# First hand-synchronised kernel for the whole layer: layernorm and rotary attention with persistent memory, then a recurrent gated FFN scan, pipelined over 32 sequences on five engines

A Trainium2 kernel in raw Bass, reviewed for correctness before it was run.

## The reference

~~~python
import numpy as np
import jax
import jax.numpy as jnp
def _softmax(x, axis=-1):
    return jax.nn.softmax(x, axis=axis)
def _gelu(x):
    return jax.nn.gelu(x, approximate=True)
def _silu(x):
    return jax.nn.silu(x)
def _sigmoid(x):
    return jax.nn.sigmoid(x)
def _layernorm(x, axis=-1, eps=1e-05):
    m = jnp.mean(x, axis=axis, keepdims=True)
    v = jnp.var(x, axis=axis, keepdims=True)
    return (x - m) / jnp.sqrt(v + eps)
def _scatter_add(tgt, idx, src, axis=0):
    return tgt.at[idx].add(src)
def _segment_sum(src, seg, n):
    return jax.ops.segment_sum(src, seg, n)
kernel_name = 'mk_seq_preln_d1_jaxref_r8_d2fe36'
def setup_inputs(seed: int=0):
    np.random.seed(seed)
    _w = jnp.asarray
    def _L0_attn_setup():
        import jax, jax.numpy as jnp
        import numpy as np
        EPS = float(np.finfo(np.float32).eps)
        THETA = 10000.0
        def rms_norm(x, weight):
            var = jnp.mean(jnp.square(x), axis=-1, keepdims=True)
            return x * jax.lax.rsqrt(var + EPS) * weight
        def rotate_half(x):
            x1 = x[..., ::2]
            x2 = x[..., 1::2]
            return jnp.stack((-x2, x1), axis=-1).reshape(x.shape)
        def apply_rope(t):
            d = t.shape[-1]
            n = t.shape[-2]
            inv_freq = 1.0 / THETA ** (jnp.arange(0, d, 2, dtype=jnp.float32) / d)
            freqs = jnp.arange(n, dtype=jnp.float32)[:, None] * inv_freq[None, :]
            freqs = jnp.repeat(freqs, 2, axis=-1)
            cos = jnp.cos(freqs).astype(t.dtype)
            sin = jnp.sin(freqs).astype(t.dtype)
            return t * cos + rotate_half(t) * sin
        key = jax.random.key(seed)
        k1, k2, k3, k4 = jax.random.split(key, 4)
        b, n, dim = (4, 256, 128)
        heads, dim_head, n_pm = (16, 64, 4)
        dim_inner = heads * dim_head
        return {'x': jax.random.normal(k1, (b, n, dim), dtype=jnp.float32), 'norm_weight': jnp.ones((dim,), dtype=jnp.float32), 'w_qkv': jax.random.normal(k2, (3 * dim_inner, dim), dtype=jnp.float32) * dim ** (-0.5), 'w_out': jax.random.normal(k3, (dim, dim_inner), dtype=jnp.float32) * dim_inner ** (-0.5), 'persist_mem': jax.random.normal(k4, (heads, n_pm, dim_head), dtype=jnp.float32)}
    _L0_attn_in = _L0_attn_setup()
    def _L0_ffn_setup():
        import jax, jax.numpy as jnp
        import numpy as np
        from jax import lax
        T, B, I, M, O = (32, 64, 128, 128, 128)
        def _xavier(key, shape):
            fan_out, fan_in = shape
            limit = float(np.sqrt(6.0 / (fan_in + fan_out)))
            return jax.random.uniform(key, shape, jnp.float32, -limit, limit)
        key = jax.random.key(seed)
        ks = jax.random.split(key, 9)
        x = jax.random.normal(ks[0], (T, B, I), jnp.float32)
        return {'x': x, 'wf': _xavier(ks[1], (M, I)), 'uf': _xavier(ks[2], (M, M)), 'bf': jnp.zeros((M,), jnp.float32), 'wi': _xavier(ks[3], (M, I)), 'ui': _xavier(ks[4], (M, M)), 'bi': jnp.zeros((M,), jnp.float32), 'wc': _xavier(ks[5], (M, I)), 'uc': _xavier(ks[6], (M, M)), 'bc': jnp.zeros((M,), jnp.float32), 'wo': _xavier(ks[7], (O, I)), 'uo': _xavier(ks[8], (O, M)), 'bo': jnp.zeros((O,), jnp.float32), 'in_c': jnp.zeros((M,), jnp.float32)}
    _L0_ffn_in = _L0_ffn_setup()
    _d = {'L0_attn_x': _L0_attn_in['x'], 'L0_attn_norm_weight': _L0_attn_in['norm_weight'], 'L0_attn_w_qkv': _L0_attn_in['w_qkv'], 'L0_attn_w_out': _L0_attn_in['w_out'], 'L0_attn_persist_mem': _L0_attn_in['persist_mem'], 'L0_ffn_wf': _L0_ffn_in['wf'], 'L0_ffn_uf': _L0_ffn_in['uf'], 'L0_ffn_bf': _L0_ffn_in['bf'], 'L0_ffn_wi': _L0_ffn_in['wi'], 'L0_ffn_ui': _L0_ffn_in['ui'], 'L0_ffn_bi': _L0_ffn_in['bi'], 'L0_ffn_wc': _L0_ffn_in['wc'], 'L0_ffn_uc': _L0_ffn_in['uc'], 'L0_ffn_bc': _L0_ffn_in['bc'], 'L0_ffn_wo': _L0_ffn_in['wo'], 'L0_ffn_uo': _L0_ffn_in['uo'], 'L0_ffn_bo': _L0_ffn_in['bo'], 'L0_ffn_in_c': _L0_ffn_in['in_c']}
    _x0 = _d['L0_attn_x']
    _d['L0_attn_x'] = jax.random.normal(jax.random.fold_in(jax.random.key(seed), 1), (32, 256, 128), dtype=_x0.dtype)
    del _x0
    return _d
def reference(L0_attn_x, L0_attn_norm_weight, L0_attn_w_qkv, L0_attn_w_out, L0_attn_persist_mem, L0_ffn_wf, L0_ffn_uf, L0_ffn_bf, L0_ffn_wi, L0_ffn_ui, L0_ffn_bi, L0_ffn_wc, L0_ffn_uc, L0_ffn_bc, L0_ffn_wo, L0_ffn_uo, L0_ffn_bo, L0_ffn_in_c):
    def _L0_attn_ref(x, norm_weight, w_qkv, w_out, persist_mem):
        import jax, jax.numpy as jnp
        import numpy as np
        EPS = float(np.finfo(np.float32).eps)
        THETA = 10000.0
        def rms_norm(x, weight):
            var = jnp.mean(jnp.square(x), axis=-1, keepdims=True)
            return x * jax.lax.rsqrt(var + EPS) * weight
        def rotate_half(x):
            x1 = x[..., ::2]
            x2 = x[..., 1::2]
            return jnp.stack((-x2, x1), axis=-1).reshape(x.shape)
        def apply_rope(t):
            d = t.shape[-1]
            n = t.shape[-2]
            inv_freq = 1.0 / THETA ** (jnp.arange(0, d, 2, dtype=jnp.float32) / d)
            freqs = jnp.arange(n, dtype=jnp.float32)[:, None] * inv_freq[None, :]
            freqs = jnp.repeat(freqs, 2, axis=-1)
            cos = jnp.cos(freqs).astype(t.dtype)
            sin = jnp.sin(freqs).astype(t.dtype)
            return t * cos + rotate_half(t) * sin
        b, n, _ = x.shape
        heads, n_pm, dim_head = persist_mem.shape
        h = rms_norm(x, norm_weight)
        qkv = h @ w_qkv.T
        q, k, v = jnp.split(qkv, 3, axis=-1)
        def split_heads(t):
            return t.reshape(b, n, heads, dim_head).transpose(0, 2, 1, 3)
        q, k, v = (split_heads(q), split_heads(k), split_heads(v))
        q = apply_rope(q)
        k = apply_rope(k)
        pm = jnp.broadcast_to(persist_mem[None], (b, heads, n_pm, dim_head))
        k = jnp.concatenate([pm, k], axis=2)
        v = jnp.concatenate([pm, v], axis=2)
        kv_len = k.shape[2]
        scale = dim_head ** (-0.5)
        scores = jnp.einsum('bhid,bhjd->bhij', q, k) * scale
        i = jnp.arange(n)[:, None]
        j = jnp.arange(kv_len)[None, :]
        causal = j <= i + (kv_len - n)
        scores = jnp.where(causal, scores, jnp.finfo(scores.dtype).min)
        attn = jax.nn.softmax(scores, axis=-1)
        out = jnp.einsum('bhij,bhjd->bhid', attn, v)
        out = out.transpose(0, 2, 1, 3).reshape(b, n, heads * dim_head)
        return out @ w_out.T
    def _L0_ffn_ref(x, wf, uf, bf, wi, ui, bi, wc, uc, bc, wo, uo, bo, in_c):
        import jax, jax.numpy as jnp
        import numpy as np
        from jax import lax
        T, B, I, M, O = (32, 64, 128, 128, 128)
        def _xavier(key, shape):
            fan_out, fan_in = shape
            limit = float(np.sqrt(6.0 / (fan_in + fan_out)))
            return jax.random.uniform(key, shape, jnp.float32, -limit, limit)
        batch = x.shape[1]
        c0 = jnp.broadcast_to(in_c, (batch, in_c.shape[0]))
        def step(c, xt):
            ft = jax.nn.sigmoid(xt @ wf.T + c @ uf.T + bf)
            it = jax.nn.sigmoid(xt @ wi.T + c @ ui.T + bi)
            gt = jnp.tanh(xt @ wc.T + c @ uc.T + bc)
            c = ft * c + it * gt
            return (c, None)
        c_final, _ = lax.scan(step, c0, x)
        h = jnp.tanh(jnp.einsum('tbi,oi->tbo', x, wo) + c_final @ uo.T + bo)
        return h
    x = L0_attn_x
    x = x + _L0_attn_ref(_layernorm(x, axis=-1), L0_attn_norm_weight, L0_attn_w_qkv, L0_attn_w_out, L0_attn_persist_mem)
    x = x + _L0_ffn_ref(_layernorm(x, axis=-1), L0_ffn_wf, L0_ffn_uf, L0_ffn_bf, L0_ffn_wi, L0_ffn_ui, L0_ffn_bi, L0_ffn_wc, L0_ffn_uc, L0_ffn_bc, L0_ffn_wo, L0_ffn_uo, L0_ffn_bo, L0_ffn_in_c)
    return x
_drawn_inputs = setup_inputs
def setup_inputs(seed=0):
    import zlib
    import numpy as np
    out = dict(_drawn_inputs(seed))
    spreads = {'L0_attn_norm_weight': (1.0, 0.2),
     'L0_ffn_bf': (0.0, 0.661),
     'L0_ffn_bi': (0.0, 0.677),
     'L0_ffn_bc': (0.0, 0.1),
     'L0_ffn_bo': (0.0, 0.1),
     'L0_ffn_in_c': (0.0, 0.8)}
    factors = {}
    for name, (base, spread) in spreads.items():
        noise = np.random.default_rng([zlib.crc32(name.encode()), seed]).standard_normal(out[name].shape)
        drawn = base * np.exp(spread * noise) if base else spread * noise
        out[name] = jnp.asarray(drawn.astype(out[name].dtype))
    for name, factor in factors.items():
        out[name] = (out[name] * factor).astype(out[name].dtype)
    return out
~~~

## The kernel

A first version; none has passed the check yet.

The kernel runs the complete pre-norm layer in one launch, with explicit semaphores and each engine's own instruction stream. A prologue normalises and transposes all of `x` and splits weights and activations into fp16 high and low halves. A software pipeline then runs three stages per trip: projection and row maxima of sequence j, attention of j-1, and the gate step of j-2. Input, residual and output-gate pre-activations stay in SBUF, so only the last four value rows of each sequence pass through DRAM, and the output is finished in one closing sweep.

~~~python
import concourse.bass as bass
from concourse import mybir
from contextlib import ExitStack
NB, NT, D = 32, 256, 128
NH, DH, NPM = 16, 64, 4
DI = NH * DH
P = 128
NPAIR = NH // 2
QT = NT // P
NKEY = NT + NPM
NK2 = NKEY - 2 * P
KPAD = 3 * P
Q1 = P - NPM
Q2 = 2 * P - NPM
SCOL = NT + (NT - Q1) + (NT - Q2)
CHUNKS = [(0, 0, 0), (1, Q1, NT), (2, Q2, NT + NT - Q1)]
SW0 = P + NPM
WS = 64.0
RS = 256.0
EPS_LN = 1e-5
EPS_RMS = 1.1920928955078125e-07
GATES = 3
CONSTS = [("cos", NT), ("sin", NT), ("ident", P), ("mask_q", SW0), ("mask_k2", NT - Q2),
          ("sel_pair", NPAIR * P), ("sel_shift", NH * P), ("ones_sum", 4 * 32)]
def const_slices():
    at, out = 0, {}
    for name, n in CONSTS:
        out[name] = (at, at + n)
        at += n
    return out, at
def wait(eng, sem, count):
    if isinstance(count, int) and count <= 0:
        return
    eng.wait_ge(sem, count)
def build(nc, x, w_qkv_t, w_out_t, norm_w, pm_k, pm_v, ffn_w, ffn_b, bo_row, consts, out):
    f32, f16, bf16 = mybir.dt.float32, mybir.dt.float16, mybir.dt.bfloat16
    ALU = mybir.AluOpType
    ACT = mybir.ActivationFunctionType
    AX = mybir.AxisListType
    CS, NCONST = const_slices()
    ctx = ExitStack()
    with ctx:
        def sb(name, shape, dt):
            return ctx.enter_context(nc.sbuf_tensor(name, shape, dt))
        def sem(name):
            return ctx.enter_context(nc.semaphore(name))
        x_sb = sb("x_sb", [P, NB, QT * D], f32)
        h_hi = sb("h_hi", [P, NB, NKEY], f16)
        h_lo = sb("h_lo", [P, NB, NKEY], f16)
        h_end = sb("h_end", [P, 2, NB * NK2], f16)
        pre = sb("pre", [P, NB, QT * D], f32)
        pre_f = pre[:, :, :].rearrange("p b n -> p (b n)")
        w_raw = pre_f[:, 0:3 * DI]
        f_raw = pre_f[:, 3 * DI:3 * DI + 8 * P]
        c_raw = pre_f[:, 3 * DI + 8 * P:3 * DI + 8 * P + NCONST]
        assert 3 * DI + 8 * P + NCONST <= NB * QT * D
        w_hi = sb("w_hi", [P, 3 * DI], f16)
        w_lo = sb("w_lo", [P, 3 * DI], f16)
        f_hi = sb("f_hi", [P, 8, P], f16)
        f_lo = sb("f_lo", [P, 8, P], f16)
        wo_sb = sb("wo_sb", [P, NPAIR, D], f32)
        cos = sb("cos", [P, NT], f32)
        sin = sb("sin", [P, NT], f32)
        ident_f = sb("ident_f", [P, P], f32)
        ident_b = sb("ident_b", [P, P], bf16)
        mask_q = sb("mask_q", [P, SW0], bf16)
        mask_k2 = sb("mask_k2", [P, NT - Q2], bf16)
        sel_pair = sb("sel_pair", [P, NPAIR, P], f16)
        sel_shift = sb("sel_shift", [P, NH, P], bf16)
        ones_sum = sb("ones_sum", [P, 4, 32], f32)
        bias_raw = sb("bias_raw", [P, 4], f32)
        bias_half = sb("bias_half", [P, 2], f32)
        nw = sb("nw", [P, 1], f32)
        bo_sb = sb("bo_sb", [1, D], f32)
        bo_one = sb("bo_one", [1, P], f32)
        pmk_raw = sb("pmk_raw", [P, NPAIR * NPM], f32)
        stats = sb("stats", [P, NB * QT, 6], f32)
        st_a = sb("st_a", [P, NB * QT], f32)
        st_b = sb("st_b", [P, NB * QT], f32)
        st_c = sb("st_c", [P, NB * QT], f32)
        st_mean = sb("st_mean", [P, NB * QT], f32)
        st_r1 = sb("st_r1", [P, NB * QT], f32)
        st_r2 = sb("st_r2", [P, NB * QT], f32)
        expo = sb("expo", [P, NB * QT], f32)
        eps = sb("eps", [P, QT], f32)
        xn0 = sb("xn0", [P, 2, QT * D], f32)
        rope_a = sb("rope_a", [P, 2, 2 * NT], f32)
        rope_b = sb("rope_b", [P, 2, 2 * NT], f32)
        q_hi = sb("q_hi", [P, NPAIR, NT], f16)
        q_lo = sb("q_lo", [P, NPAIR, NT], f16)
        k_hi = sb("k_hi", [P, NPAIR, KPAD], f16)
        k_lo = sb("k_lo", [P, NPAIR, KPAD], f16)
        v_sb = sb("v_sb", [P, 2, DI], f32)
        v2_sb = sb("v2_sb", [P, DI], f32)
        nmax = sb("nmax", [P, QT, NH], f32)
        nres = sb("nres", [P, QT, NH], f32)
        nsplit = sb("nsplit", [P, QT, 3, 32], bf16)
        nmax_t = sb("nmax_t", [96, NT], bf16)
        prob = sb("prob", [P, 4, 2, SCOL], f32)
        raw = sb("raw", [P, NPAIR, NT], f32)
        linv = sb("linv", [P, NT], f32)
        linv_hi = sb("linv_hi", [P, NT], f16)
        linv_lo = sb("linv_lo", [P, NT], f16)
        x1 = sb("x1", [P, QT * D], f32)
        sx = sb("sx", [P, QT, 6], f32)
        sx_a = sb("sx_a", [P, QT], f32)
        sx_b = sb("sx_b", [P, QT], f32)
        sx_c = sb("sx_c", [P, QT], f32)
        sx_mean = sb("sx_mean", [P, QT], f32)
        sx_r = sb("sx_r", [P, QT], f32)
        xn = sb("xn", [P, QT * D], f32)
        xt_hi = sb("xt_hi", [P, NT], f16)
        xt_lo = sb("xt_lo", [P, NT], f16)
        th = sb("th", [P, GATES, NT], f32)
        ga = sb("ga", [P, NT], f32)
        gb = sb("gb", [P, NT], f32)
        c2 = sb("c2", [P, NT], f32)
        c_hi = sb("c_hi", [P, NT], f16)
        c_lo = sb("c_lo", [P, NT], f16)
        cf = sb("cf", [P, QT * D], f32)
        v2_dram = nc.dram_tensor("v2_scratch", [P, DI], f32, kind="Internal").ap()
        bank = [ctx.enter_context(nc.psum_tensor(f"bank{i}", [P, 512], f32)) for i in range(8)]
        ps_proj = [bank[0], bank[1]]
        ps_st = [bank[2], bank[3]]
        ps_sm = bank[4]
        ps_pv = bank[5]
        ps_sum = bank[6]
        ps_misc = bank[7]
        S = {n: sem(n) for n in (
            "ld_x0 ld_x1 ld_x2 ld_x3 ld_w ld_c ld_small ld_wo "
            "casts_act casts_dve casts_pool stats_done rstd0 xn0_ready xt0_ready h_hi_done h_lo_done h_end_done v2_ready v2_copied v2_stored "
            "qk_proj qk_read rope_mul rope_sum q_hi_done q_lo_done sm_ready max_done split_done nmax_tr nmax_copied "
            "st_ready exp_done causal_done pv_ready raw_done sum_ready linv_done r_ready norm_done y_ready x1_done x1_saved "
            "v_ready v_done v_pm v_k2 sx_done sx_rstd xn_ready xt_ready xt_hi_done xt_lo_done gate_ready gate_read state_done "
            "cf_ready cf_done fin_sum fin_tanh fin_out stored "
            "dve_pro dve_a dve_b dve_c pool_pro pool_b act_pro").split()}
        DVE_A, DVE_B, DVE_C, POOL_B = 5, 9, 4, 2
        SHUF = [i ^ 1 for i in range(32)]
        nchunk = 4
        xb = NB // nchunk
        ld_x = [S[f"ld_x{i}"] for i in range(nchunk)]
        x_d = x.rearrange("b (q p) d -> p b q d", p=P)
        out_d = out.rearrange("b (q p) d -> p b q d", p=P)
        def at3(t, b):
            return t[:, b, :] if isinstance(b, int) else t[:, bass.ds(b, 1), :].rearrange("p o n -> p (o n)")
        def at3s(t, b, lo, hi):
            return t[:, b, lo:hi] if isinstance(b, int) else t[:, bass.ds(b, 1), lo:hi].rearrange("p o n -> p (o n)")
        def iterations(eng, body):
            for j in (0, 1, 2):
                body(j, True, j >= 1, j >= 2)
            with eng.Fori(3, NB) as j:
                body(j, True, True, True)
            body(NB, False, True, True)
            body(NB + 1, False, False, True)
        block = ctx.enter_context(nc.Block())
        @block.sync
        def _(sp):
            for i in range(nchunk):
                sp.dma_start(x_sb[:, i * xb:(i + 1) * xb, :].rearrange("p b (q d) -> p b q d", q=QT),
                             x_d[:, i * xb:(i + 1) * xb, :, :]).then_inc(ld_x[i], 16)
            sp.dma_start(wo_sb[:, :, :], w_out_t.rearrange("(c p) d -> p c d", p=P)).then_inc(S["ld_wo"], 16)
            sp.wait_ge(S["v2_copied"], 2)
            sp.dma_start(v2_dram, raw[:, 0:4, :].rearrange("p c n -> p (c n)")).then_inc(S["v2_stored"], 16)
            sp.wait_ge(S["v2_stored"], 16)
            def body(j, a, b, c):
                if not a:
                    return
                wait(sp, S["pv_ready"], NPAIR * j)
                if isinstance(j, int) and j == 0:
                    sp.wait_ge(S["casts_pool"], 2)
                src = v2_dram[NPM * j:NPM * j + NPM, :] if isinstance(j, int) else v2_dram[bass.ds(j * NPM, NPM), :]
                sp.dma_start(v2_sb[0:NK2, :], src).then_inc(S["v_k2"], 16)
                sp.wait_ge(S["v_done"], 4 * j + 2)
                sp.dma_start(v_sb[0:NPM, 0, :], pm_v).then_inc(S["v_pm"], 16)
            iterations(nc.sync, body)
            for g in range(8):
                sp.wait_ge(S["fin_out"], g + 1)
                sp.dma_start(out_d[:, 4 * g:4 * g + 4, :, :],
                             x_sb[:, 4 * g:4 * g + 4, :].rearrange("p b (q d) -> p b q d", q=QT)).then_inc(S["stored"], 16)
            sp.wait_ge(S["stored"], 16 * 8)
        @block.gpsimd
        def _(pool):
            G = nc.gpsimd
            G.memset(expo[:, :], -0.5).then_inc(S["casts_pool"], 1)
            G.memset(v2_sb[:, :], 0.0).then_inc(S["casts_pool"], 1)
            G.memset(nsplit[:, :, :, :], 0.0).then_inc(S["casts_pool"], 1)
            G.memset(k_hi[:, :, :], 0.0).then_inc(S["casts_pool"], 1)
            G.memset(k_lo[:, :, :], 0.0).then_inc(S["casts_pool"], 1)
            G.memset(h_hi[:, :, 0:NPM], 0.0).then_inc(S["casts_pool"], 1)
            G.memset(h_lo[:, :, 0:NPM], 0.0).then_inc(S["casts_pool"], 1)
            G.memset(bo_one[:, :], WS).then_inc(S["casts_pool"], 1)
            G.memset(eps[:, :], EPS_LN).then_inc(S["casts_pool"], 1)
            chain = [0]
            def link(ins):
                chain[0] += 1
                ins.then_inc(S["pool_pro"], 1)
                pool.wait_ge(S["pool_pro"], chain[0])
            pool.wait_ge(S["casts_pool"], 1)
            pool.wait_ge(S["stats_done"], 1)
            link(G.tensor_scalar(st_a[:, :], st_b[:, :], EPS_LN, None, ALU.add))
            link(G.tensor_tensor(st_r1[:, :], st_a[:, :], expo[:, :], ALU.pow))
            link(G.tensor_tensor(st_a[:, :], st_r1[:, :], st_r1[:, :], ALU.mult))
            link(G.tensor_tensor(st_c[:, :], st_a[:, :], st_b[:, :], ALU.mult))
            link(G.tensor_scalar(st_c[:, :], st_c[:, :], EPS_RMS, None, ALU.add))
            link(G.tensor_tensor(st_r2[:, :], st_c[:, :], expo[:, :], ALU.pow))
            G.tensor_tensor(st_r1[:, :], st_r1[:, :], st_r2[:, :], ALU.mult).then_inc(S["rstd0"], 1)
            def body(j, a, b, c):
                bj = j - 1
                for s in range(NPAIR):
                    slot = s % 2
                    if a:
                        pool.wait_ge(S["qk_read"], NPAIR * j + s + 1)
                        rb = rope_b[:, slot, :].rearrange("p (u n) -> p u n", u=2)
                        sn = sin[:, :].unsqueeze(1).to_broadcast([P, 2, NT])
                        G.tensor_tensor(rb, rb, sn, ALU.mult).then_inc(S["rope_mul"], 1)
                    if b:
                        pool.wait_ge(S["exp_done"], NH * bj + 2 * s + 2)
                        pool.wait_ge(S["casts_pool"], 9)
                        c0 = prob[:, s % 4, :, 0:P]
                        c1 = prob[:, s % 4, :, NT:NT + P]
                        G.affine_select(out=c0, in_=c0, compare_op=ALU.is_ge, fill=0.0, base=NPM,
                                        pattern=[[0, 2], [1, P]], channel_multiplier=-1)
                        G.affine_select(out=c1, in_=c1, compare_op=ALU.is_ge, fill=0.0, base=0,
                                        pattern=[[0, 2], [1, P]], channel_multiplier=-1).then_inc(S["causal_done"], 1)
                    if a:
                        pool.wait_ge(S["rope_mul"], NPAIR * j + s + 1)
                        G.tensor_tensor(rope_a[:, slot, :], rope_a[:, slot, :], rope_b[:, slot, :],
                                        ALU.add).then_inc(S["rope_sum"], 1)
                if b:
                    pool.wait_ge(S["sx_done"], bj + 1)
                    G.tensor_tensor(sx_b[:, :], sx_a[:, :], eps[:, :], ALU.add).then_inc(S["pool_b"], 1)
                    pool.wait_ge(S["pool_b"], bj + 1)
                    G.tensor_tensor(sx_r[:, :], sx_b[:, :], expo[:, 0:QT], ALU.pow).then_inc(S["sx_rstd"], 1)
                    G.tensor_copy(at3(x_sb, bj), x1[:, :]).then_inc(S["x1_saved"], 1)
            iterations(nc.gpsimd, body)
        @block.scalar
        def _(act):
            A = nc.scalar
            act.dma_start(w_raw, w_qkv_t).then_inc(S["ld_w"], 16)
            act.dma_start(c_raw, consts).then_inc(S["ld_c"], 16)
            act.dma_start(f_raw, ffn_w).then_inc(S["ld_small"], 16)
            act.dma_start(bias_raw[:, :], ffn_b).then_inc(S["ld_small"], 16)
            act.dma_start(nw[:, :], norm_w).then_inc(S["ld_small"], 16)
            act.dma_start(bo_sb[:, :], bo_row).then_inc(S["ld_small"], 16)
            act.dma_start(pmk_raw[:, :], pm_k).then_inc(S["ld_small"], 16)
            act.wait_ge(S["ld_w"], 16)
            A.activation(w_hi[:, :], w_raw, ACT.Copy, scale=WS).then_inc(S["casts_act"], 1)
            act.wait_ge(S["ld_small"], 80)
            fr = f_raw.rearrange("p (g n) -> p g n", g=8)
            A.activation(f_hi[:, 0:4, :], fr[:, 0:4, :], ACT.Copy, scale=WS).then_inc(S["casts_act"], 1)
            A.activation(f_hi[:, 4:8, :], fr[:, 4:8, :], ACT.Copy, scale=WS / 2).then_inc(S["casts_act"], 1)
            A.activation(bias_half[:, :], bias_raw[:, 0:2], ACT.Copy, scale=0.5).then_inc(S["casts_act"], 1)
            act.wait_ge(S["ld_c"], 16)
            def const(name):
                return c_raw[:, CS[name][0]:CS[name][1]]
            A.copy(cos[:, :], const("cos")).then_inc(S["casts_act"], 1)
            A.copy(sin[:, :], const("sin")).then_inc(S["casts_act"], 1)
            A.copy(ident_f[:, :], const("ident")).then_inc(S["casts_act"], 1)
            A.copy(ident_b[:, :], const("ident")).then_inc(S["casts_act"], 1)
            A.copy(mask_q[:, :], const("mask_q")).then_inc(S["casts_act"], 1)
            A.copy(mask_k2[:, :], const("mask_k2")).then_inc(S["casts_act"], 1)
            A.copy(sel_pair[:, :, :].rearrange("p c n -> p (c n)"), const("sel_pair")).then_inc(S["casts_act"], 1)
            A.copy(sel_shift[:, :, :].rearrange("p c n -> p (c n)"), const("sel_shift")).then_inc(S["casts_act"], 1)
            A.copy(ones_sum[:, :, :].rearrange("p c n -> p (c n)"), const("ones_sum")).then_inc(S["casts_act"], 1)
            with nc.scalar.Fori(0, NB // 2) as i:
                for u in range(2):
                    b = i * 2 + u
                    act.wait_ge(S["xt0_ready"], b + 1)
                    A.activation(at3s(h_hi, b, NPM, NKEY), bank[u][:, 0:NT], ACT.Copy,
                                 scale=nw[:, :]).then_inc(S["h_hi_done"], 1)
            for u in range(2):
                act.wait_ge(S["v2_ready"], u + 1)
                A.activation(raw[:, 2 * u:2 * u + 2, :].rearrange("p c n -> p (c n)"), bank[2 + u][:, :], ACT.Copy,
                             scale=1.0 / WS).then_inc(S["v2_copied"], 1)
            def hi(j, s):
                act.wait_ge(S["rope_sum"], NPAIR * j + s + 1)
                wait(act, S["st_ready"], NH * (j - 1) + 2 * s + 2)
                if isinstance(j, int) and j == 0 and s == 0:
                    act.wait_ge(S["casts_pool"], 5)
                A.activation(q_hi[:, s, :], rope_a[:, s % 2, 0:NT], ACT.Copy)
                A.activation(k_hi[:, s, NPM:NKEY], rope_a[:, s % 2, NT:2 * NT], ACT.Copy).then_inc(S["q_hi_done"], 1)
            def exp(bj, h):
                s = h // 2
                act.wait_ge(S["st_ready"], NH * bj + h + 1)
                if h % 2 == 0:
                    wait(act, S["sum_ready"], 4 * bj + (s - 4) // 2 + 1)
                A.activation(prob[:, s % 4, h % 2, :], ps_st[h % 2][:, 0:SCOL], ACT.Exp,
                             scale=DH ** -0.5).then_inc(S["exp_done"], 1)
            def raw_copy(bj, s):
                act.wait_ge(S["pv_ready"], NPAIR * bj + s + 1)
                if s == 0:
                    wait(act, S["y_ready"], bj)
                if isinstance(bj, int) and bj == 0 and s == 0:
                    act.wait_ge(S["v2_stored"], 16)
                A.activation(raw[:, s, :], ps_pv[:, 0:NT], ACT.Copy, scale=1.0 / RS).then_inc(S["raw_done"], 1)
            def body(j, a, b, c):
                bj, cj = j - 1, j - 2
                for s in range(NPAIR):
                    if b:
                        exp(bj, 2 * s)
                    if a and s >= 1:
                        hi(j, s - 1)
                    if b:
                        exp(bj, 2 * s + 1)
                    if b and s >= 1:
                        raw_copy(bj, s - 1)
                    if c and s == 1:
                        act.wait_ge(S["xt_ready"], cj + 1)
                        wait(act, S["gate_ready"], 2 * cj)
                        A.activation(xt_hi[:, :], ps_misc[:, 0:NT], ACT.Copy).then_inc(S["xt_hi_done"], 1)
                    if c and s == 3:
                        act.wait_ge(S["gate_ready"], 2 * cj + 1)
                        wait(act, S["state_done"], cj)
                        A.activation(th[:, 0, :], ps_proj[0][:, 0:NT], ACT.Tanh, bias=bias_half[:, 0:1],
                                     scale=0.5 / WS)
                        A.activation(th[:, 1, :], ps_proj[0][:, NT:2 * NT], ACT.Tanh, bias=bias_half[:, 1:2],
                                     scale=0.5 / WS).then_inc(S["gate_read"], 1)
                        act.wait_ge(S["gate_ready"], 2 * cj + 2)
                        A.activation(th[:, 2, :], ps_proj[1][:, 0:NT], ACT.Tanh, bias=bias_raw[:, 2:3],
                                     scale=1.0 / WS)
                        A.activation(at3(pre, cj), ps_proj[1][:, NT:2 * NT], ACT.Copy).then_inc(S["gate_read"], 1)
                if a:
                    hi(j, NPAIR - 1)
                if b:
                    raw_copy(bj, NPAIR - 1)
                if a:
                    for n in range(4):
                        act.wait_ge(S["v_ready"], 4 * j + n + 1)
                        A.activation(v_sb[:, n // 2, (n % 2) * 512:(n % 2) * 512 + 512], ps_proj[n % 2][:, :], ACT.Copy,
                                     scale=1.0 / WS).then_inc(S["v_done"], 1)
                    act.wait_ge(S["nmax_tr"], j + 1)
                    A.copy(nmax_t[:, :], ps_sum[:, :].bitcast(bf16)[0:96, 0:NT]).then_inc(S["nmax_copied"], 1)
            iterations(nc.scalar, body)
            act.wait_ge(S["cf_ready"], 1)
            A.copy(cf[:, :], ps_misc[:, 0:NT]).then_inc(S["cf_done"], 1)
            for g in range(8):
                act.wait_ge(S["fin_sum"], g + 1)
                v = pre[:, 4 * g:4 * g + 4, :]
                A.activation(v, v, ACT.Tanh, scale=1.0 / WS).then_inc(S["fin_tanh"], 1)
        @block.vector
        def _(dve):
            V = nc.vector
            chain = [0]
            def link(ins):
                chain[0] += 1
                ins.then_inc(S["dve_pro"], 1)
                dve.wait_ge(S["dve_pro"], chain[0])
            dve.wait_ge(S["casts_act"], 1)
            V.scalar_tensor_tensor(w_lo[:, :], w_raw, WS, w_hi[:, :], ALU.mult, ALU.subtract).then_inc(S["casts_dve"], 1)
            dve.wait_ge(S["casts_act"], 3)
            fr = f_raw.rearrange("p (g n) -> p g n", g=8)
            V.scalar_tensor_tensor(f_lo[:, 0:4, :], fr[:, 0:4, :], WS, f_hi[:, 0:4, :], ALU.mult,
                                   ALU.subtract).then_inc(S["casts_dve"], 1)
            V.scalar_tensor_tensor(f_lo[:, 4:8, :], fr[:, 4:8, :], WS / 2, f_hi[:, 4:8, :], ALU.mult,
                                   ALU.subtract).then_inc(S["casts_dve"], 1)
            dve.wait_ge(S["casts_pool"], 5)
            pk = pmk_raw[:, :].rearrange("p (c n) -> p c n", c=NPAIR)
            link(V.tensor_copy(k_hi[:, :, 0:NPM], pk))
            V.tensor_tensor(k_lo[:, :, 0:NPM], pk, k_hi[:, :, 0:NPM], ALU.subtract).then_inc(S["casts_dve"], 1)
            link(V.memset(c2[:, :], 2.0))
            link(V.tensor_scalar(c2[:, :], c2[:, :], bias_raw[:, 3:4], None, ALU.mult))
            link(V.tensor_copy(c_hi[:, :], c2[:, :]))
            link(V.tensor_tensor(c_lo[:, :], c2[:, :], c_hi[:, :], ALU.subtract))
            for i in range(nchunk):
                dve.wait_ge(ld_x[i], 16)
                with nc.vector.Fori(i * xb * QT, (i + 1) * xb * QT) as t:
                    xt = x_sb[:, :, :].rearrange("p b (q d) -> p (b q) d", q=QT)
                    V.bn_stats(stats[:, bass.ds(t, 1), :].rearrange("p o n -> p (o n)"),
                               xt[:, bass.ds(t, 1), :].rearrange("p o n -> p (o n)"))
            link(V.memset(gb[:, :], 0.0))
            def moments(src, diff, tmp, mean, var, lnk):
                lnk(V.tensor_tensor(diff, src[:, :, 1], src[:, :, 4], ALU.subtract))
                lnk(V.tensor_tensor(mean, src[:, :, 1], src[:, :, 4], ALU.add))
                lnk(V.tensor_tensor(tmp, src[:, :, 2], src[:, :, 5], ALU.add))
                lnk(V.scalar_tensor_tensor(diff, diff, 0.25, diff, ALU.mult, ALU.mult))
                lnk(V.tensor_scalar(mean, mean, 0.5, None, ALU.mult))
                return V.scalar_tensor_tensor(var, tmp, 1.0 / D, diff, ALU.mult, ALU.add)
            moments(stats[:, :, :], st_a[:, :], st_c[:, :], st_mean[:, :], st_b[:, :], link).then_inc(S["stats_done"], 1)
            dve.wait_ge(S["rstd0"], 1)
            def xn0_of(b, u, q):
                t = b * QT + q
                mean = st_mean[:, bass.ds(t, 1)]
                r = st_r1[:, bass.ds(t, 1)]
                xin = x_sb[:, bass.ds(b, 1), q * D:(q + 1) * D].rearrange("p o n -> p (o n)")
                return V.tensor_scalar(xn0[:, u, q * D:(q + 1) * D], xin, mean, r, ALU.subtract, ALU.mult)
            with nc.vector.Fori(0, NB // 2) as i:
                for u in range(2):
                    b = i * 2 + u
                    dve.wait_ge(S["xt0_ready"], b - u)
                    xn0_of(b, u, 0)
                    xn0_of(b, u, 1).then_inc(S["xn0_ready"], 1)
                for u in range(2):
                    b = i * 2 + u
                    dve.wait_ge(S["h_hi_done"], b + 1)
                    V.scalar_tensor_tensor(at3s(h_lo, b, NPM, NKEY), bank[u][:, 0:NT], nw[:, :],
                                           at3s(h_hi, b, NPM, NKEY), ALU.mult, ALU.subtract).then_inc(S["h_lo_done"], 1)
            dve.wait_ge(S["h_lo_done"], NB)
            for u, h in enumerate((h_hi, h_lo)):
                V.tensor_copy(h_end[:, u, :].rearrange("p (b n) -> p b n", n=NK2),
                              h[:, :, 2 * P:NKEY]).then_inc(S["h_end_done"], 1)
            def body(j, a, b, c):
                bj, cj = j - 1, j - 2
                ka, kb, kc = [0], [0], [0]
                def link_a(ins):
                    ka[0] += 1
                    ins.then_inc(S["dve_a"], 1)
                    dve.wait_ge(S["dve_a"], DVE_A * j + ka[0])
                def link_b(ins):
                    kb[0] += 1
                    ins.then_inc(S["dve_b"], 1)
                    dve.wait_ge(S["dve_b"], DVE_B * bj + kb[0])
                def link_c(ins):
                    kc[0] += 1
                    ins.then_inc(S["dve_c"], 1)
                    dve.wait_ge(S["dve_c"], DVE_C * cj + kc[0])
                def low(s):
                    dve.wait_ge(S["q_hi_done"], NPAIR * j + s + 1)
                    V.tensor_tensor(q_lo[:, s, :], rope_a[:, s % 2, 0:NT], q_hi[:, s, :], ALU.subtract)
                    V.tensor_tensor(k_lo[:, s, NPM:NKEY], rope_a[:, s % 2, NT:2 * NT], k_hi[:, s, NPM:NKEY],
                                    ALU.subtract).then_inc(S["q_lo_done"], 1)
                def maxima(h):
                    dve.wait_ge(S["sm_ready"], NH * j + h + 1)
                    V.tensor_reduce(nmax[:, 0, h:h + 1], ps_sm[:, 0:SW0], AX.X, ALU.max, negate=True)
                    V.tensor_reduce(nmax[:, 1, h:h + 1], ps_sm[:, SW0:SW0 + NKEY], AX.X, ALU.max,
                                    negate=True).then_inc(S["max_done"], 1)
                for s in range(NPAIR):
                    if a:
                        dve.wait_ge(S["qk_proj"], NPAIR * j + s + 1)
                        qk = ps_proj[s % 2][:, :].rearrange("p (u n) -> p u n", u=2)
                        cs = cos[:, :].unsqueeze(1).to_broadcast([P, 2, NT])
                        V.tensor_tensor(rope_a[:, s % 2, :].rearrange("p (u n) -> p u n", u=2), qk, cs, ALU.mult)
                        V.stream_shuffle(rope_b[:, s % 2, :], ps_proj[s % 2][:, :], SHUF).then_inc(S["qk_read"], 1)
                        if s >= 2:
                            maxima(2 * s - 4)
                            maxima(2 * s - 3)
                        if s >= 1:
                            low(s - 1)
                    if c and s == 0:
                        dve.wait_ge(S["sx_rstd"], cj + 1)
                        wait(dve, S["xt_ready"], cj)
                        for q in range(QT):
                            last = V.tensor_scalar(xn[:, q * D:(q + 1) * D], x1[:, q * D:(q + 1) * D],
                                                   sx_mean[:, q:q + 1], sx_r[:, q:q + 1], ALU.subtract, ALU.mult)
                        last.then_inc(S["xn_ready"], 1)
                    if c and s == 1:
                        dve.wait_ge(S["xt_hi_done"], cj + 1)
                        V.tensor_tensor(xt_lo[:, :], ps_misc[:, 0:NT], xt_hi[:, :], ALU.subtract).then_inc(S["xt_lo_done"], 1)
                    if c and s == 4:
                        dve.wait_ge(S["gate_read"], 2 * cj + 2)
                        link_c(V.scalar_tensor_tensor(ga[:, :], th[:, 0, :], 1.0, c2[:, :], ALU.add, ALU.mult))
                        link_c(V.scalar_tensor_tensor(gb[:, :], th[:, 1, :], 1.0, th[:, 2, :], ALU.add, ALU.mult))
                        link_c(V.scalar_tensor_tensor(c2[:, :], ga[:, :], 0.5, gb[:, :], ALU.mult, ALU.add))
                        link_c(V.tensor_copy(c_hi[:, :], c2[:, :]))
                        V.tensor_tensor(c_lo[:, :], c2[:, :], c_hi[:, :], ALU.subtract).then_inc(S["state_done"], 1)
                if a:
                    low(NPAIR - 1)
                    maxima(12)
                    maxima(13)
                if b:
                    dve.wait_ge(S["sum_ready"], 4 * bj + 4)
                    link_b(V.reciprocal(linv[:, :], ps_sum[:, 0:NT]))
                    link_b(V.tensor_scalar(linv[:, :], linv[:, :], RS, None, ALU.mult))
                    link_b(V.tensor_copy(linv_hi[:, :], linv[:, :]))
                    V.tensor_tensor(linv_lo[:, :], linv[:, :], linv_hi[:, :], ALU.subtract).then_inc(S["linv_done"], 1)
                if a:
                    maxima(14)
                    maxima(15)
                    dve.wait_ge(S["max_done"], NH * j + NH)
                    if isinstance(j, int) and j == 0:
                        dve.wait_ge(S["casts_pool"], 3)
                    link_a(V.tensor_copy(nsplit[:, :, 0, 0:NH], nmax[:, :, :]))
                    link_a(V.tensor_tensor(nres[:, :, :], nmax[:, :, :], nsplit[:, :, 0, 0:NH], ALU.subtract))
                    link_a(V.tensor_copy(nsplit[:, :, 1, 0:NH], nres[:, :, :]))
                    link_a(V.tensor_tensor(nres[:, :, :], nres[:, :, :], nsplit[:, :, 1, 0:NH], ALU.subtract))
                    link_a(V.tensor_copy(nsplit[:, :, 2, 0:NH], nres[:, :, :]))
                    V.memset(nres[:, :, :], 0.0).then_inc(S["split_done"], 1)
                if b:
                    dve.wait_ge(S["raw_done"], NPAIR * bj + NPAIR)
                    for n in range(4):
                        dve.wait_ge(S["r_ready"], 4 * bj + n + 1)
                        r = (ps_misc, ps_sum)[n % 2]
                        o = raw[:, 2 * n:2 * n + 2, :].rearrange("p c n -> p (c n)")
                        V.tensor_tensor(o, r[:, :], o, ALU.mult).then_inc(S["norm_done"], 1)
                    dve.wait_ge(S["y_ready"], bj + 1)
                    wait(dve, S["x1_saved"], bj)
                    V.tensor_tensor(x1[:, :], ps_misc[:, 0:QT * D], at3(x_sb, bj), ALU.add).then_inc(S["x1_done"], 1)
                    dve.wait_ge(S["x1_done"], bj + 1)
                    V.bn_stats(sx[:, 0, :], x1[:, 0:D])
                    link_b(V.bn_stats(sx[:, 1, :], x1[:, D:2 * D]))
                    moments(sx[:, :, :], sx_b[:, :], sx_c[:, :], sx_mean[:, :], sx_a[:, :], link_b).then_inc(S["sx_done"], 1)
                assert not a or ka[0] == DVE_A
                assert not b or kb[0] == DVE_B, kb
                assert not c or kc[0] == DVE_C
            iterations(nc.vector, body)
            dve.wait_ge(S["cf_done"], 1)
            def fin_add(g):
                v = pre[:, 4 * g:4 * g + 4, :]
                V.tensor_tensor(v, v, cf[:, :].unsqueeze(1).to_broadcast([P, 4, QT * D]), ALU.add).then_inc(S["fin_sum"], 1)
            def fin_res(g):
                dve.wait_ge(S["fin_tanh"], g + 1)
                v = pre[:, 4 * g:4 * g + 4, :]
                o = x_sb[:, 4 * g:4 * g + 4, :]
                V.tensor_tensor(o, o, v, ALU.add).then_inc(S["fin_out"], 1)
            dve.wait_ge(S["x1_saved"], NB)
            fin_add(0)
            for g in range(1, 8):
                fin_add(g)
                fin_res(g - 1)
            fin_res(7)
        @block.tensor
        def _(pe):
            T = nc.tensor
            pe.wait_ge(S["casts_act"], 13)
            with nc.tensor.Fori(0, NB // 2) as i:
                for u in range(2):
                    b = i * 2 + u
                    pe.wait_ge(S["xn0_ready"], b + 1)
                    pe.wait_ge(S["h_lo_done"], b - u)
                    for q in range(QT):
                        last = T.transpose(bank[u][:, q * P:(q + 1) * P], xn0[:, u, q * D:(q + 1) * D], ident_f[:, :])
                    last.then_inc(S["xt0_ready"], 1)
            pe.wait_ge(S["h_lo_done"], NB)
            pe.wait_ge(S["h_end_done"], 2)
            pe.wait_ge(S["casts_dve"], 4)
            pe.wait_ge(S["casts_pool"], 8)
            SPLIT = [(0, 0), (0, 1), (1, 0)]
            H, W, FW = (h_hi, h_lo), (w_hi, w_lo), (f_hi, f_lo)
            for u in range(2):
                for i, (p, q) in enumerate(SPLIT):
                    last = T.matmul(bank[2 + u][:, :], h_end[:, p, :], W[q][:, 2 * DI + u * 512:2 * DI + u * 512 + 512],
                                    start=(i == 0), stop=(i == 2))
                last.then_inc(S["v2_ready"], 1)
            pe.wait_ge(S["v2_copied"], 2)
            pe.wait_ge(S["ld_wo"], 16)
            def project(j, s):
                if s >= 2:
                    pe.wait_ge(S["qk_read"], NPAIR * j + s - 1)
                else:
                    wait(pe, S["v_done"], 4 * j - 1 + s)
                for u in range(2):
                    col = u * DI + s * P
                    for i, (p, q) in enumerate(SPLIT):
                        last = T.matmul(ps_proj[s % 2][:, u * NT:(u + 1) * NT], W[q][:, col:col + P],
                                        at3s(H[p], j, NPM, NKEY), start=(i == 0), stop=(i == 2))
                last.then_inc(S["qk_proj"], 1)
            def values(j):
                for n in range(4):
                    if n < 2:
                        pe.wait_ge(S["qk_read"], NPAIR * j + 7 + n)
                    else:
                        pe.wait_ge(S["v_done"], 4 * j + n - 1)
                    kc, col = n // 2, 2 * DI + (n % 2) * 512
                    for i, (p, q) in enumerate(SPLIT):
                        last = T.matmul(ps_proj[n % 2][:, :], at3s(H[p], j, kc * P, kc * P + P), W[q][:, col:col + 512],
                                        start=(i == 0), stop=(i == 2))
                    last.then_inc(S["v_ready"], 1)
            def scores_for_max(j, h):
                s, e = h // 2, h % 2
                if e == 0:
                    pe.wait_ge(S["q_hi_done"], NPAIR * j + s + 1)
                wait(pe, S["max_done"], NH * j + h)
                rows = slice(64 * e, 64 * e + 64)
                for q, c0, n in ((0, 0, SW0), (1, SW0, NKEY)):
                    T.matmul(ps_sm[:, c0:c0 + n], q_hi[rows, s, q * P:(q + 1) * P], k_hi[rows, s, 0:n],
                             start=True, stop=False)
                    last = T.matmul(ps_sm[:, c0 + n - SW0:c0 + n], ident_b[:, :], mask_q[:, :], start=False, stop=True)
                last.then_inc(S["sm_ready"], 1)
            def transpose_max(j):
                pe.wait_ge(S["split_done"], j + 1)
                wait(pe, S["norm_done"], 4 * j)
                o = ps_sum[:, :].bitcast(bf16)
                for q in range(QT):
                    last = T.transpose(o[0:96, q * P:(q + 1) * P], nsplit[:, q, :, :].rearrange("p a b -> p (a b)"),
                                       ident_b[:, :])
                last.then_inc(S["nmax_tr"], 1)
            def scores_t(bj, h):
                s, e = h // 2, h % 2
                if h == 0:
                    pe.wait_ge(S["nmax_copied"], bj + 1)
                if e == 0:
                    pe.wait_ge(S["q_lo_done"], NPAIR * bj + s + 1)
                wait(pe, S["exp_done"], NH * bj + h - 1)
                rows = slice(64 * e, 64 * e + 64)
                ps = ps_st[e]
                for kc, q0, c0 in CHUNKS:
                    o = ps[:, c0:c0 + NT - q0]
                    for i, (kk, qq) in enumerate(((k_hi, q_hi), (k_hi, q_lo), (k_lo, q_hi))):
                        T.matmul(o, kk[rows, s, kc * P:(kc + 1) * P], qq[rows, s, q0:NT], start=(i == 0), stop=False)
                    last = T.matmul(o, sel_shift[0:96, h, :], nmax_t[:, q0:NT], start=False, stop=(kc < 2))
                last = T.matmul(o, ident_b[:, :], mask_k2[:, :], start=False, stop=True)
                last.then_inc(S["st_ready"], 1)
            def attend(bj, s):
                pe.wait_ge(S["causal_done"], NPAIR * bj + s + 1)
                wait(pe, S["raw_done"], NPAIR * bj + s)
                if s == 0:
                    pe.wait_ge(S["v_done"], 4 * bj + 4)
                    pe.wait_ge(S["v_pm"], 16 * bj + 16)
                    pe.wait_ge(S["v_k2"], 16 * bj + 16)
                for kc, q0, c0 in CHUNKS:
                    for e in range(2):
                        col = (2 * s + e) * DH
                        v = v_sb[:, kc, col:col + DH] if kc < 2 else v2_sb[:, col:col + DH]
                        last = T.matmul(ps_pv[64 * e:64 * e + 64, q0:NT], v, prob[:, s % 4, e, c0:c0 + NT - q0],
                                        start=(kc == 0), stop=(kc == 2))
                last.then_inc(S["pv_ready"], 1)
            def sums(bj, g):
                if g == 0:
                    pe.wait_ge(S["nmax_copied"], bj + 1)
                for kc, q0, c0 in CHUNKS:
                    for r in range(4):
                        last = T.matmul(ps_sum[32 * r:32 * r + 32, q0:NT], ones_sum[:, g, :],
                                        prob[:, (2 * g + r // 2) % 4, r % 2, c0:c0 + NT - q0],
                                        start=(g == 0 and kc == 0), stop=(g == 3 and kc == 2))
                last.then_inc(S["sum_ready"], 1)
            def spread(bj):
                pe.wait_ge(S["linv_done"], bj + 1)
                for n in range(4):
                    if n >= 2:
                        pe.wait_ge(S["norm_done"], 4 * bj + n - 1)
                    r = (ps_misc, ps_sum)[n % 2]
                    for u in range(2):
                        T.matmul(r[:, u * NT:(u + 1) * NT], sel_pair[:, 2 * n + u, :], linv_hi[:, :], start=True, stop=False)
                        last = T.matmul(r[:, u * NT:(u + 1) * NT], sel_pair[:, 2 * n + u, :], linv_lo[:, :],
                                        start=False, stop=True)
                    last.then_inc(S["r_ready"], 1)
            def project_out(bj):
                pe.wait_ge(S["norm_done"], 4 * bj + 4)
                for q in range(QT):
                    for s in range(NPAIR):
                        last = T.matmul(ps_misc[:, q * D:(q + 1) * D], raw[:, s, q * P:(q + 1) * P], wo_sb[:, s, :],
                                        start=(s == 0), stop=(s == NPAIR - 1))
                last.then_inc(S["y_ready"], 1)
            def transpose_xn(cj):
                pe.wait_ge(S["xn_ready"], cj + 1)
                for q in range(QT):
                    last = T.transpose(ps_misc[:, q * P:(q + 1) * P], xn[:, q * D:(q + 1) * D], ident_f[:, :])
                last.then_inc(S["xt_ready"], 1)
            def gates(j, cj, a):
                pe.wait_ge(S["xt_lo_done"], cj + 1)
                wait(pe, S["state_done"], cj)
                X, C = (xt_hi, xt_lo), (c_hi, c_lo)
                if a:
                    pe.wait_ge(S["qk_read"], NPAIR * j + 3)
                for g in range(GATES):
                    if g == 2 and a:
                        pe.wait_ge(S["qk_read"], NPAIR * j + 4)
                    o = ps_proj[g // 2][:, (g % 2) * NT:(g % 2) * NT + NT]
                    for i, (p, q) in enumerate(SPLIT):
                        T.matmul(o, FW[q][:, g, :], X[p][:, :], start=(i == 0), stop=False)
                    for i, (p, q) in enumerate(SPLIT):
                        last = T.matmul(o, FW[q][:, 4 + g, :], C[p][:, :], start=False, stop=(i == 2))
                    if g == 1:
                        last.then_inc(S["gate_ready"], 1)
                for t in range(QT):
                    for i, (p, q) in enumerate(SPLIT):
                        last = T.matmul(ps_proj[1][:, NT + t * D:NT + (t + 1) * D], X[p][:, t * P:(t + 1) * P],
                                        FW[q][:, 3, :], start=(i == 0), stop=(i == 2))
                last.then_inc(S["gate_ready"], 1)
            def body(j, a, b, c):
                bj, cj = j - 1, j - 2
                for s in range(NPAIR):
                    if a:
                        if c and s in (4, 5):
                            pe.wait_ge(S["gate_read"], 2 * cj + s - 3)
                        project(j, s)
                    if b:
                        scores_t(bj, 2 * s)
                        scores_t(bj, 2 * s + 1)
                        if s >= 1:
                            attend(bj, s - 1)
                        if s in (2, 4, 6):
                            sums(bj, s // 2 - 1)
                    if a and s >= 2:
                        scores_for_max(j, 2 * s - 4)
                        scores_for_max(j, 2 * s - 3)
                    if c and s == 1:
                        transpose_xn(cj)
                    if c and s == 3:
                        gates(j, cj, a)
                if b:
                    attend(bj, NPAIR - 1)
                    sums(bj, 3)
                if a:
                    scores_for_max(j, 12)
                    scores_for_max(j, 13)
                    values(j)
                    scores_for_max(j, 14)
                    scores_for_max(j, 15)
                if b:
                    spread(bj)
                if a:
                    transpose_max(j)
                if b:
                    project_out(bj)
            iterations(nc.tensor, body)
            pe.wait_ge(S["state_done"], NB)
            C = (c_hi, c_lo)
            for t in range(QT):
                o = ps_misc[:, t * D:(t + 1) * D]
                for i, (p, q) in enumerate(SPLIT):
                    T.matmul(o, C[p][:, t * P:(t + 1) * P], FW[q][:, 7, :], start=(i == 0), stop=False)
                last = T.matmul(o, bo_one[:, :], bo_sb[:, :], start=False, stop=True)
            last.then_inc(S["cf_ready"], 1)
def constants():
    import numpy as np
    cols, n = const_slices()
    c = np.zeros((P, n), np.float32)
    def put(name, a):
        c[:a.shape[0], cols[name][0]:cols[name][1]] = a
    f = np.arange(0, DH, 2, dtype=np.float32) / np.float32(DH)
    inv = (np.float32(1.0) / np.power(np.float32(10000.0), f)).astype(np.float32)
    ang = np.arange(NT, dtype=np.float32)[:, None] * inv[None, :]
    ang = np.repeat(ang, 2, axis=1).T
    sign = np.where(np.arange(DH) % 2 == 0, -1.0, 1.0).astype(np.float32)[:, None]
    put("cos", np.tile(np.cos(ang), (2, 1)) / np.float32(WS))
    put("sin", np.tile(np.sin(ang) * sign, (2, 1)) / np.float32(WS))
    put("ident", np.eye(P, dtype=np.float32))
    p = np.arange(P)[:, None]
    put("mask_q", np.where(np.arange(SW0)[None, :] > p + NPM, -1e30, 0.0))
    put("mask_k2", np.where((np.arange(NT - Q2)[None, :] < p), -1e30, 0.0))
    sel = np.zeros((P, NPAIR, P))
    shift = np.zeros((P, NH, P))
    for h in range(NH):
        sel[32 * (h % 4) + h // 4, h // 2, 64 * (h % 2):64 * (h % 2) + 64] = 1.0
        shift[[h, 32 + h, 64 + h], h, :] = 1.0
    put("sel_pair", sel.reshape(P, -1))
    put("sel_shift", shift.reshape(P, -1))
    ones = np.zeros((P, 4, 32))
    for g in range(4):
        ones[:, g, g::4] = 1.0
    put("ones_sum", ones.reshape(P, -1))
    return c
def kernel(**inputs):
    import numpy as np
    import concourse.bacc as bacc
    from concourse import mybir as mb
    from concourse.bass_utils import run_bass_kernel_spmd
    a = {k[3:]: np.asarray(v) for k, v in inputs.items()}
    pm = a["attn_persist_mem"]
    ffn = [a["ffn_" + n] for n in ("wf", "wi", "wc", "wo", "uf", "ui", "uc", "uo")]
    arrays = {
        "x": a["attn_x"],
        "w_qkv_t": a["attn_w_qkv"].T,
        "w_out_t": a["attn_w_out"].T,
        "norm_w": a["attn_norm_weight"].reshape(D, 1),
        "pm_k": pm.reshape(NPAIR, 2, NPM, DH).transpose(1, 3, 0, 2).reshape(P, NPAIR * NPM),
        "pm_v": pm.transpose(1, 0, 2).reshape(NPM, DI),
        "ffn_w": np.concatenate([w.T for w in ffn], axis=1),
        "ffn_b": np.stack([a["ffn_" + n] for n in ("bf", "bi", "bc", "in_c")], axis=1),
        "bo_row": a["ffn_bo"].reshape(1, D),
        "consts": constants(),
    }
    arrays = {k: np.ascontiguousarray(v) for k, v in arrays.items()}
    nc = bacc.Bacc("TRN2", target_bir_lowering=False, num_devices=1)
    args = [nc.dram_tensor(k, v.shape, mb.dt.from_np(v.dtype), kind="ExternalInput").ap() for k, v in arrays.items()]
    args.append(nc.dram_tensor("out", (NB, NT, D), mb.dt.float32, kind="ExternalOutput").ap())
    build(nc, *args)
    r = run_bass_kernel_spmd(nc, [arrays], core_ids=[0])
    return r.results[0]["out"]
~~~

## The check

The check is the build for the chip, then a run in the instruction-level simulator with its race detector on. The run must end, and the outputs must be finite and agree with the reference within bounds. The ways it can end:

A. it passes
B. a data race: two accesses to the same memory (SBUF, PSUM or DRAM) that nothing orders, a PSUM bank conflict among them
C. a semaphore race: a wait that different increments can meet, or an increment or clear that is not ordered with a wait and can change what the wait sees
D. deadlock or hang: instructions wait on each other for ever, whether the build finds the cycle, the simulator stops, or the run times out
E. NaN or inf turns up in an output or on the way
F. wrong values: finite, but they differ from the reference by more than the check allows
G. a read of memory that was never written or still holds another tile's data, or an access out of bounds
H. the build refuses the kernel: no space, an operand or instruction that the hardware rules do not allow, or a check of the builder such as low-precision accumulation
I. the chip stops the program with an error

## The review, before the run

**SBUF budget.** The tensors sum to 212,364 bytes per partition. Padding each to 32 bytes gives 212,640. The Trainium skill, "SBUF — State Buffer", gives about 208 KiB usable. It fits with about 200 bytes to spare, so coarser padding or many builder constants would break it. The staging alias needs 3072+1024+3976 = 8072 of the 8192 words in `pre`. ACT first overwrites `pre` after `gate_ready`, which follows PE's `casts_dve` wait of 4.

**Projection banks.** `project` s≥2 waits `qk_read` 8j+s-1. For s=0 and s=1 it waits `v_done` 4j-1 and 4j, the copies of values n=2 and n=3. `gates` takes the banks after 8j+3 and 8j+4. `project` 4 and 5 then wait `gate_read` 2cj+1 and 2cj+2. In trip 32 the projection waits are absent, but `attend(31,0)` has already waited `v_done` 128.

**`ps_misc` and `ps_sum`.**
- `transpose_xn` follows `xn_ready`, which follows DVE's read of y.
- `spread` follows `gates`, which waited `xt_lo_done`; n=2 and n=3 wait `norm_done`.
- `transpose_max` waits `norm_done` 4j, and `sums` g=0 waits `nmax_copied`.

**Reused buffers.**
- `prob` slot s%4 waits `sum_ready` 4bj+(s-4)//2+1. That is 4bj-1 at s=0, 4bj at s=2 and 4bj+1 at s=4, each matching the `sums` call that read the slot.
- `q_hi`/`k_hi` rewrites wait `st_ready` 16(j-1)+2s+2, and `scores_t` had waited `q_lo_done`.
- `rope_a`/`rope_b` slots return after `low(s-2)`, which waited ACT, which waited Pool.
- `v_sb` is rewritten only after `raw_copy(bj, 7)` saw the last `pv_ready`.
- `v2_sb` waits `pv_ready` 8j. `raw` waits `y_ready`, and `v2_stored` the first time.
- `nsplit` has no direct wait against the earlier transpose, but `sum_ready` 4bj+4 implies `nmax_copied`, hence that transpose.
- `sx_b` is shared by DVE and Pool; `sx_rstd` cj+1 orders its reuse.

**Same-engine dependencies.** DVE chains go through `link`, `link_a`, `link_b` and `link_c`, with 5, 9 and 4 increments per trip, matching the constants. The bn_stats loop is closed by the linked memset. Pool waits on `rope_mul` and `pool_b`. ACT's own `bias_half` is covered through PE's `casts_act` 13.

**Deadlock.** The tail of a trip was walked: `hi(7)`, `low(7)`, maxima 12–13, `values`, linv, maxima 14–15, split, norm, `transpose_max`, `nmax_copied`. Each wait points to an earlier step in another engine's order. Trips 0, 1, 32 and 33 also close.

**Semaphores.** Shared DMA counters are waited only at their totals (`ld_small` 80, `stored` 128) or have one transfer in flight (`v_k2`, `v_pm`).

**PSUM accumulation.** `attend` starts two 64-row halves and `sums` four 32-row quadrants of one bank. The Trainium skill, "PSUM — Partial Sum Buffer", makes the cleared region bank × quadrant, so these starts do not disturb each other. Later groups in a bank start only after earlier ones finish. Stop lands only on a sub-range of columns (252:256 in `attend`); the chip gives stop no effect.

**Layout and masks.** Key ≤ query+4 becomes base 4 for chunk 0, base 0 for chunk 1 from query 124, and `mask_k2` for the last four keys. Pad keys are zeroed in `k_hi` and `k_lo`, then masked with -1e30. All 392 score columns are written. Sum row 32(h%4)+h//4 agrees with `sel_pair`.

**Numerics.** The hi/lo products drop only lo·lo. The 64, 1/64, 256 and 1/256 factors cancel. With c2 = 2c and half-scaled U, the tanh form gives f·c + i·g. Every `ps_sum` row holds a positive sum, so the reciprocal stays finite.

**Least trust.** The SBUF margin of about 200 bytes comes first. Next are the builder's acceptance of `ALU.pow` on Pool `tensor_tensor`, the positional `tensor_reduce` arguments, and fp32 matmuls at output partition 96. None of these shows a definite fault in the code.

A 0.52, B 0.13, C 0.02, D 0.05, E 0.02, F 0.08, G 0.03, H 0.14, I 0.01

Forecast: A

## The result

The version failed with a data race.

~~~text
RaceCondition: Single-core race (core 0)
WRITE(rope_a) without proper synchronization with prior op READ(rope_a) which is DVE instruction #183, but this WRITE is only synchronized with DVE instructions through #180.
Prior Instruction I-1305 : DVE TensorTensor wait:S[q_hi_done]>=1 out=[dt.float16@q_lo_set:[[2048, 128], [1, 256]]] in=[dt.float32@rope_a_set:[[1024, 128], [1, 256]], dt.float16@q_hi_set:[[2048, 128], [1, 256]]] op=AluOpType.subtract 
Current Instruction I-1308 : DVE TensorTensor wait:S[qk_proj]>=3 out=[dt.float32@rope_a_set:[[1024, 128], [1, 512]]] in=[dt.float32@bank0_set:[[512, 128], [1, 512]], dt.float32@cos_set:[[256, 128], [0, 2], [1, 256]]] op=AluOpType.mult 
~~~

## The repair

A later version passed the same check. Against the failing version:

~~~diff
--- before.py
+++ after.py
@@ -82,6 +82,7 @@
         st_r1 = sb("st_r1", [P, NB * QT], f32)
         st_r2 = sb("st_r2", [P, NB * QT], f32)
         expo = sb("expo", [P, NB * QT], f32)
+        gate_col = sb("gate_col", [P, NPAIR], f32)
         eps = sb("eps", [P, QT], f32)
         xn0 = sb("xn0", [P, 2, QT * D], f32)
         rope_a = sb("rope_a", [P, 2, 2 * NT], f32)
@@ -134,7 +135,7 @@
             "v_ready v_done v_pm v_k2 sx_done sx_rstd xn_ready xt_ready xt_hi_done xt_lo_done gate_ready gate_read state_done "
             "cf_ready cf_done fin_sum fin_tanh fin_out stored "
             "dve_pro dve_a dve_b dve_c pool_pro pool_b act_pro").split()}
-        DVE_A, DVE_B, DVE_C, POOL_B = 5, 9, 4, 2
+        DVE_A, DVE_B, DVE_C = 4, 9, 4
         SHUF = [i ^ 1 for i in range(32)]
         nchunk = 4
         xb = NB // nchunk
@@ -215,7 +216,7 @@
                         G.tensor_tensor(rb, rb, sn, ALU.mult).then_inc(S["rope_mul"], 1)
                     if b:
                         pool.wait_ge(S["exp_done"], NH * bj + 2 * s + 2)
-                        pool.wait_ge(S["casts_pool"], 9)
+                        G.tensor_tensor(gate_col[:, s:s + 1], expo[:, 0:1], expo[:, 0:1], ALU.mult)
                         c0 = prob[:, s % 4, :, 0:P]
                         c1 = prob[:, s % 4, :, NT:NT + P]
                         G.affine_select(out=c0, in_=c0, compare_op=ALU.is_ge, fill=0.0, base=NPM,
@@ -426,6 +427,7 @@
                 for s in range(NPAIR):
                     if a:
                         dve.wait_ge(S["qk_proj"], NPAIR * j + s + 1)
+                        wait(dve, S["q_lo_done"], NPAIR * j + s - 1)
                         qk = ps_proj[s % 2][:, :].rearrange("p (u n) -> p u n", u=2)
                         cs = cos[:, :].unsqueeze(1).to_broadcast([P, 2, NT])
                         V.tensor_tensor(rope_a[:, s % 2, :].rearrange("p (u n) -> p u n", u=2), qk, cs, ALU.mult)
@@ -466,14 +468,14 @@
                     maxima(14)
                     maxima(15)
                     dve.wait_ge(S["max_done"], NH * j + NH)
+                    wait(dve, S["nmax_tr"], j)
                     if isinstance(j, int) and j == 0:
                         dve.wait_ge(S["casts_pool"], 3)
                     link_a(V.tensor_copy(nsplit[:, :, 0, 0:NH], nmax[:, :, :]))
                     link_a(V.tensor_tensor(nres[:, :, :], nmax[:, :, :], nsplit[:, :, 0, 0:NH], ALU.subtract))
                     link_a(V.tensor_copy(nsplit[:, :, 1, 0:NH], nres[:, :, :]))
                     link_a(V.tensor_tensor(nres[:, :, :], nres[:, :, :], nsplit[:, :, 1, 0:NH], ALU.subtract))
-                    link_a(V.tensor_copy(nsplit[:, :, 2, 0:NH], nres[:, :, :]))
-                    V.memset(nres[:, :, :], 0.0).then_inc(S["split_done"], 1)
+                    V.tensor_copy(nsplit[:, :, 2, 0:NH], nres[:, :, :]).then_inc(S["split_done"], 1)
                 if b:
                     dve.wait_ge(S["raw_done"], NPAIR * bj + NPAIR)
                     for n in range(4):
~~~

## Which parts matter

Each of these was run through the same check:

- only the part of the repair at lines 85 to 85 (from `eps = sb("eps", [P, QT], f32)`) of the failing version: failed with a data race, as before
- only the part of the repair at lines 137 to 137 (from `DVE_A, DVE_B, DVE_C, POOL_B = 5, 9, 4, 2`) of the failing version: was refused by the build ("AssertionError:  /   line 340, in build: @block.vector /   line 494, in _: iterations(nc.vector, body)")
- only the part of the repair at lines 429 to 429 (from `qk = ps_proj[s % 2][:, :].rearrange("p (u n) -> p u n", u=2)`) of the failing version: passed the check
- only the part of the repair at lines 469 to 469 (from `if isinstance(j, int) and j == 0:`) of the failing version: failed with a data race, as before
- only the part of the repair at lines 475 to 476 (from `link_a(V.tensor_copy(nsplit[:, :, 2, 0:NH], nres[:, :, :]))`) of the failing version: was refused by the build ("AssertionError:  /   line 340, in build: @block.vector /   line 493, in _: iterations(nc.vector, body)")

## Why

The fault is on the Vector engine, between two of its own instructions. They share the two-slot buffer `rope_a`.

For pair s, DVE writes slot s%2: `V.tensor_tensor(rope_a[:, s % 2, :]..., qk, cs, ALU.mult)`. Later `low(s)` reads that slot twice, for `q_lo` and for `k_lo`. `low(s)` runs at step s+1 (`if s >= 1: low(s - 1)`), except `low(7)`, which runs after the last step. The multiply two pairs later, in the next trip for s=6 and s=7, then overwrites the same slot. Its only wait is `dve.wait_ge(S["qk_proj"], NPAIR * j + s + 1)`.

The message fixes the trip. `q_hi_done>=1` is `low(0)` in trip 0, run at s=1. `qk_proj>=3` is the multiply at s=2 in trip 0. Both touch slot 0.

DVE's order there is:

- s=0: multiply, shuffle
- s=1: multiply, shuffle, then the `q_lo` and `k_lo` subtractions of `low(0)`
- s=2: multiply

The `q_lo` subtraction is #183. Counting back, #182 and #181 are the shuffle and multiply of s=1, and #180 is the shuffle of s=0.

The wait carries order exactly to #180. `project(0, 2)` waits `qk_read` for `NPAIR * j + s - 1` = 1, which the s=0 shuffle raises. The other path gives no more: `q_hi_done` 1 follows `rope_sum` 1, which follows `qk_read` 1. The completion of `low(0)` raises `q_lo_done`, but only PE waits on that, in `scores_t` one trip later. The read at #183 and the rewrite are therefore ordered by DVE program order alone, which the checker does not accept.

The same counting leaves s=3 of trip 0 open. `project(0, 3)` waits `qk_read` 2, and `max_done` 1 comes from `maxima(0)`, which precedes `low(1)`. The printed message names only the first pair.

The cure is one line: `wait(dve, S["q_lo_done"], NPAIR * j + s - 1)`. The last reader of the slot is `low(s - 2)`, which raises `q_lo_done` to 8j+s-1. At s=2 in trip 0 that is 1. At s=0 and s=1 of later trips it names `low(6)` and `low(7)` of the trip before. In trip 0 the counts -1 and 0 are skipped. The increment sits on the `k_lo` subtraction, issued after the `q_lo` one, and the checker accepts it as covering both. This part alone passed, so it is sufficient for this check. It makes the writer wait for the reader's completion, so it adds the missing order and does not merely quiet the check.

The rest is not needed for this check:

- The `nmax_tr` wait alone failed with a data race as before.
- The `gate_col` declaration alone also failed as before. Its use in Pool's loop, where it replaces the `casts_pool` 9 wait, was not run alone.
- `DVE_A` 5 to 4 and the removal of the `nres` memset belong together. Each alone breaks the link count, which agrees with `assert not a or ka[0] == DVE_A`, and the build refused both. Together without the cure: not run.
- Dropping `POOL_B` has no effect, since nothing shown uses it.

The evidence does not say why those other lines were changed.

## On a chip

Harm on a chip is not shown. The Trainium skill, "PSUM — Partial Sum Buffer", calls the VectorE queue strict FIFO, so the later write would have to overtake an earlier read in the same queue. "VectorE: DVE Perf Modes" measures stale data without a semaphore only for read-after-write, and neither that page nor any run above tests this write-after-read.

## The review in hindsight

The step that failed is "`rope_a`/`rope_b` slots return after `low(s-2)`, which waited ACT, which waited Pool." It looked at the right buffer and the right reader, and the waits it names do cover ACT's and Pool's reads of the slots; they do not cover DVE's own read. It then took the reader's place earlier in DVE's program as a guarantee that the read had finished. What `low(s-2)` itself waited for says nothing about who waits for `low(s-2)`.

The paragraph on same-engine dependencies listed the `link` chains and checked their counts, but beyond the bn_stats loop it did not ask which DVE pairs lie outside a chain. `low` uses no link.

Two lines would have shown the gap. `q_lo_done` is raised by `low` and waited on only by `scores_t`. For s >= 2 the multiply's one wait, `qk_proj`, reaches back through `pe.wait_ge(S["qk_read"], NPAIR * j + s - 1)` to the shuffle of step s-2, which precedes `low(s-2)`. For s=2 that is semaphore value 1 and the s=0 shuffle.

The review gave B 0.13 and put its least trust in SBUF space and builder acceptance, neither of which failed.

## What to carry to other kernels

In a hand-synchronised kernel, check a rotating buffer's reuse within one engine as strictly as across engines: the race detector did not accept program order between a read and a later overwrite on DVE. For each overwrite, name the last reader on each engine, find the semaphore that reader raises, and follow the overwriter's waits back with real numbers to see whether they reach it. A semaphore raised by the reader orders nothing for the overwriter unless the overwriter waits on it, directly or through another engine; here one such wait was enough to pass.
